# A change to a kernel

A Trainium2 kernel in Tile for eight cores. Each change is traced through the code before it is run; then its result is given, and at the end why.

## The inputs

From the reference program:

~~~python
kernel_name = 'mk_prb_d1_jaxref_r4_43d43f'
_drawn_inputs = setup_float32
def setup_float32(seed: int=0):
    np.random.seed(seed)
    _w = jnp.asarray
    def _L0_attn_setup():
        import jax, jax.numpy as jnp
        import numpy as np
        DIM = 256
        B, S = (4, 1024)
        key = jax.random.key(0)
        ks = jax.random.split(key, 7)
        s = 1.0 / np.sqrt(DIM)
        return {'x': jax.random.normal(ks[0], (B, S, DIM), dtype=jnp.float32), 'wq': jax.random.uniform(ks[1], (DIM, DIM), minval=-s, maxval=s, dtype=jnp.float32), 'bq': jax.random.uniform(ks[2], (DIM,), minval=-s, maxval=s, dtype=jnp.float32), 'wk': jax.random.uniform(ks[3], (DIM, DIM), minval=-s, maxval=s, dtype=jnp.float32), 'bk': jax.random.uniform(ks[4], (DIM,), minval=-s, maxval=s, dtype=jnp.float32), 'wv': jax.random.uniform(ks[5], (DIM, DIM), minval=-s, maxval=s, dtype=jnp.float32), 'bv': jax.random.uniform(ks[6], (DIM,), minval=-s, maxval=s, dtype=jnp.float32)}
    _L0_attn_in = _L0_attn_setup()
    def _L0_ffn_setup():
        import jax, jax.numpy as jnp
        import numpy as np
        ALPHA = 1.0
        key = jax.random.key(0)
        ks = jax.random.split(key, 7)
        B, S, IN, OUT = (8, 2048, 256, 256)
        RANK, DDIM, UDIM = (4, 100, 50)
        return {'hidden_states': jax.random.normal(ks[0], (B, S, IN), dtype=jnp.float32), 'W': jax.random.normal(ks[1], (OUT, IN), dtype=jnp.float32) * 0.02, 'b': jax.random.normal(ks[2], (OUT,), dtype=jnp.float32) * 0.02, 'lora_down': jax.random.normal(ks[3], (RANK, DDIM), dtype=jnp.float32) * 0.1, 'lora_up': jax.random.normal(ks[4], (UDIM, RANK), dtype=jnp.float32) * 0.1, 'down_aux': jax.random.normal(ks[5], (DDIM, IN), dtype=jnp.float32) * 0.03, 'up_aux': jax.random.normal(ks[6], (OUT, UDIM), dtype=jnp.float32) * 0.03}
    _L0_ffn_in = _L0_ffn_setup()
    _d = {'L0_attn_x': _L0_attn_in['x'], 'L0_attn_wq': _L0_attn_in['wq'], 'L0_attn_bq': _L0_attn_in['bq'], 'L0_attn_wk': _L0_attn_in['wk'], 'L0_attn_bk': _L0_attn_in['bk'], 'L0_attn_wv': _L0_attn_in['wv'], 'L0_attn_bv': _L0_attn_in['bv'], 'L0_ffn_W': _L0_ffn_in['W'], 'L0_ffn_b': _L0_ffn_in['b'], 'L0_ffn_lora_down': _L0_ffn_in['lora_down'], 'L0_ffn_lora_up': _L0_ffn_in['lora_up'], 'L0_ffn_down_aux': _L0_ffn_in['down_aux'], 'L0_ffn_up_aux': _L0_ffn_in['up_aux']}
    _x0 = _d['L0_attn_x']
    _d['L0_attn_x'] = jax.random.normal(jax.random.fold_in(jax.random.key(0), 1), (8, 1024, 256), dtype=_x0.dtype)
    del _x0
    return _d
def setup_float32(seed=0):
    import zlib
    import numpy as np
    out = dict(_drawn_inputs(seed))
    spreads = {}
    factors = {'L0_attn_wq': 4.408,
     'L0_attn_bq': 8.0,
     'L0_attn_wk': 4.331,
     'L0_attn_bk': 64.0,
     'L0_ffn_b': 2.923,
     'L0_ffn_lora_down': 2.965,
     'L0_ffn_lora_up': 3.319,
     'L0_ffn_down_aux': 3.093,
     'L0_ffn_up_aux': 3.071,
     'L0_attn_bv': 3.235}
    for name, (base, spread) in spreads.items():
        noise = np.random.default_rng([zlib.crc32(name.encode()), seed]).standard_normal(out[name].shape)
        drawn = base * np.exp(spread * noise) if base else spread * noise
        out[name] = jnp.asarray(drawn.astype(out[name].dtype))
    for name, factor in factors.items():
        out[name] = (out[name] * factor).astype(out[name].dtype)
    return out
def setup_inputs():
    return {k: jnp.asarray(v).astype(jnp.bfloat16) for k, v in setup_float32(0).items()}
~~~

## The kernel

This version passes the check below.

~~~python
import concourse.bass as bass
import concourse.tile as tile
from concourse import mybir
from concourse.libnrt import PhysicalAddress, get_dma_mask_from_physical, logical_to_physical_core_id
from concourse.kernels.custom_comms.mesh import tile_mesh_allgather_device
from concourse.masks import make_identity
BF = mybir.dt.bfloat16
F32 = mybir.dt.float32
ACT = mybir.ActivationFunctionType
ALU = mybir.AluOpType
AX = mybir.AxisListType
ET = mybir.EngineType
NT = 8
D = 256
def input_shard_spec():
    return {"L0_attn_x": (("core_a", "core_b", "hbm"), None, None)}
def _route(arm, src_rank, dst_rank):
    first = arm.logical - arm.logical % 8
    src = logical_to_physical_core_id(first + src_rank, arm.node_id_4, trn_type="TRN2")
    dst = logical_to_physical_core_id(first + dst_rank, arm.node_id_4, trn_type="TRN2")
    pa = PhysicalAddress.from_phys(dst, node_id=arm.node_id_4)
    return pa, get_dma_mask_from_physical(src, dst)
CHUNKS = ((0, 2), (2, 2), (4, 2), (6, 1), (7, 1))
SHIFT = 24.0
FP = 16
INV_LO, INV_HI = 1e-20, 1e25
def kernel(tc, ins, outs):
    nc = tc.nc
    x, out = ins["L0_attn_x"], outs[0]
    with (
        tc.tile_pool(name="const", bufs=1) as cp,
        tc.tile_pool(name="work", bufs=3) as wp,
        tc.tile_pool(name="ps", bufs=8, space=bass.MemoryType.PSUM) as ps,
    ):
        x_sb = cp.tile([128, NT, D], BF, name="x_sb")
        w = {n: cp.tile([128, 2, D], BF, name=n) for n in ("L0_attn_wq", "L0_attn_wk", "L0_attn_wv", "L0_ffn_W")}
        wq, wk, wv, wf = w.values()
        bq = cp.tile([128, 2], BF, name="bq")
        ldT = cp.tile([100, 4], BF, name="ldT")
        da = cp.tile([100, D], BF, name="da")
        lu = cp.tile([50, 4], BF, name="lu")
        ua = cp.tile([128, 2, 50], BF, name="ua")
        bvb = cp.tile([128, 2, D], BF, name="bvb")
        bb = cp.tile([128, D], F32, name="bb")
        ident = cp.tile([128, 128], BF, name="ident")
        warm = cp.tile([128, 512], BF, name="warm")
        eps = cp.tile([128, 1], F32, name="eps")
        shift = cp.tile([128, 1], F32, name="shift")
        stats = cp.tile([128, NT, 6], F32, name="stats")
        mv = cp.tile([128, NT, 2], F32, name="mv")
        lnv = cp.tile([128, NT], F32, name="lnv")
        rstd = cp.tile([128, NT], F32, name="rstd")
        xn = cp.tile([128, NT, D], BF, name="xn")
        xnT = cp.tile([128, 2, NT * 128], BF, name="xnT")
        A = cp.tile([128, 2, D], BF, name="A")
        cb = cp.tile([128, 2], F32, name="cb")
        GT = cp.tile([128, 2, NT * 128], BF, name="GT")
        wvT = cp.tile([128, 2, D], BF, name="wvT")
        weT = cp.tile([128, 2, D], BF, name="weT")
        uaT = cp.tile([50, D], BF, name="uaT")
        lr = cp.tile([128, 2, D], BF, name="lr")
        V = cp.tile([128, NT, D + 8], BF, name="V")
        R = cp.tile([128, NT, D], F32, name="R")
        PT = [cp.tile([128, NT, n * 128], BF, name=f"PT{c}") for c, (_, n) in enumerate(CHUNKS)]
        rl = cp.tile([128, NT], F32, name="rl")
        ge = cp.tile([128, NT], F32, name="ge")
        good = cp.tile([128, NT], BF, name="good")
        ones = cp.tile([128, FP], BF, name="ones")
        count = cp.tile([FP, 1], F32, name="count")
        counts = cp.tile([FP, 8], F32, name="counts")
        total_good = cp.tile([FP, 1], F32, name="total_good")
        bad = cp.tile([FP, 1], mybir.dt.int32, name="bad")
        recv = [cp.tile([128, 7, D], BF, name=f"recv{t}") for t in range(NT - 1)]
        near = cp.tile([128, 3, D], BF, name="near")
        far = cp.tile([128, 4, D], BF, name="far")
        o_sb = [cp.tile([128, D], BF, name=f"o{t}") for t in range(NT)]
        out_v = out.rearrange("r (p t) d -> t p r d", p=128)
        def load(eng, tile, name, pat=None, **kw):
            src = ins[name]
            eng.dma_start(out=tile, in_=src.rearrange(pat, **kw) if pat else src[:, :])
        def stat(t):
            nc.vector.bn_stats(stats[:, t], x_sb[:, t])
        def aggr(t):
            nc.vector.bn_aggr(mv[:, t], stats[:, t])
        def rs(h):
            ts = slice(2 * h, 2 * h + 2)
            nc.scalar.activation(lnv[:, ts], mv[:, ts, 1], ACT.Ln, bias=eps[:])
            yield
            nc.scalar.activation(rstd[:, ts], lnv[:, ts], ACT.Exp, scale=-0.5)
            yield
        def norm(t, eng):
            eng.tensor_scalar(xn[:, t], x_sb[:, t], mv[:, t, 0:1], rstd[:, t : t + 1], ALU.subtract, ALU.mult)
        pts = {}
        def trans(t):
            h, u = divmod(t, 2)
            if u == 0:
                pts[h] = ps.tile([128, 2, 2, 128], BF, name="pt", tag="ps")
            for c in range(2):
                nc.tensor.transpose(pts[h][:, c, u], xn[:, t, c * 128 : (c + 1) * 128], ident[:])
        def evac(h, copy):
            copy(xnT[:, :, h * 256 : (h + 1) * 256], pts[h][:].rearrange("p c t s -> p c (t s)"))
        def make_a():
            pa = ps.tile([128, 512], F32, name="pa", tag="ps")
            for i in range(2):
                for oc in range(2):
                    nc.tensor.matmul(
                        pa[:, i * D : (i + 1) * D], wq[:, oc, i * 128 : (i + 1) * 128], wk[:, oc], start=oc == 0, stop=oc == 1
                    )
            nc.scalar.activation(A[:].rearrange("p c o -> p (c o)"), pa[:], ACT.Copy, scale=1.0 / 16)
        def make_cb():
            pcb = ps.tile([128, 512], F32, name="pcb", tag="ps")
            for j in range(2):
                for oc in range(2):
                    nc.tensor.matmul(
                        pcb[:, j : j + 1], wk[:, oc, j * 128 : (j + 1) * 128], bq[:, oc : oc + 1], start=oc == 0, stop=oc == 1
                    )
            nc.scalar.activation(cb[:], pcb[:, :2], ACT.Copy, scale=1.0 / 16)
        def make_wvT():
            pw = ps.tile([128, 2, 2, 128], F32, name="pw", tag="ps")
            for ic in range(2):
                for oc in range(2):
                    nc.tensor.matmul(pw[:, ic, oc], wv[:, oc, ic * 128 : (ic + 1) * 128], ident[:], start=True, stop=True)
            nc.scalar.copy(wvT[:].rearrange("p c o -> p (c o)"), pw[:].rearrange("p c o i -> p (c o i)"))
        def make_weT():
            pu = ps.tile([128, 2, 128], BF, name="pu", tag="ps")
            for oc in range(2):
                nc.tensor.transpose(pu[:50, oc], ua[:, oc], ident[:])
            yield
            nc.scalar.copy(uaT[:], pu[:50].rearrange("p c o -> p (c o)"))
            yield
            pw = ps.tile([128, 512], F32, name="pw", tag="ps")
            for ic in range(2):
                isl = slice(ic * 128, (ic + 1) * 128)
                for oc in range(2):
                    nc.tensor.matmul(
                        pw[:, ic * D + oc * 128 : ic * D + (oc + 1) * 128], wf[:, oc, isl], ident[:], start=oc + ic == 0, stop=False, skip_group_check=True
                    )
            pl = ps.tile([128, 512], F32, name="pl", tag="ps")
            nc.tensor.matmul(pl[:4, :D], ldT[:], da[:], start=True, stop=True)
            nc.tensor.matmul(pl[:4, D:], lu[:], uaT[:], start=True, stop=True)
            yield
            nc.scalar.copy(lr[:4].rearrange("p c o -> p (c o)"), pl[:4, :])
            yield
            for ic in range(2):
                isl = slice(ic * 128, (ic + 1) * 128)
                nc.tensor.matmul(pw[:, ic * D : (ic + 1) * D], lr[:, 0, isl], lr[:, 1], start=False, stop=True, skip_group_check=True)
            yield
            nc.scalar.copy(weT[:].rearrange("p c o -> p (c o)"), pw[:])
            yield
        def make_g(c):
            cs = slice(c * 256, (c + 1) * 256)
            pg = ps.tile([128, 512], F32, name="pg", tag="ps")
            for j in range(2):
                for i in range(2):
                    nc.tensor.matmul(pg[:, j * 256 : (j + 1) * 256], A[:, i, j * 128 : (j + 1) * 128], xnT[:, i, cs], start=i == 0, stop=i == 1)
            yield
            nc.scalar.activation(GT[:, 0, cs], pg[:, :256], ACT.Identity, bias=cb[:, 0:1])
            if c == 0:
                yield
            if c < 2:
                nc.scalar.activation(GT[:, 1, cs], pg[:, 256:], ACT.Identity, bias=cb[:, 1:2])
            else:
                nc.vector.tensor_scalar(GT[:, 1, cs], pg[:, 256:], cb[:, 1:2], None, ALU.add)
            yield
        def scores(c, *units):
            t0, n = CHUNKS[c]
            cs = slice(t0 * 128, (t0 + n) * 128)
            for u in units:
                ks = range(u * 4 // n, (u + 1) * 4 // n)
                s = ps.tile([128, 4 // n, n * 128], F32, name="s", tag="ps")
                for k in ks:
                    for j in range(2):
                        nc.tensor.matmul(s[:, k - ks[0]], xnT[:, j, k * 128 : (k + 1) * 128], GT[:, j, cs], start=j == 0, stop=j == 1)
                nc.scalar.activation(PT[c][:, ks[0] : ks[-1] + 1], s[:], ACT.Exp, bias=shift[:])
        def value(h):
            pv = ps.tile([128, 2, D], F32, name="pv", tag="ps")
            for u in range(2):
                t = 2 * h + u
                for i in range(2):
                    nc.tensor.matmul(pv[:, u], xnT[:, i, t * 128 : (t + 1) * 128], wvT[:, i], start=i == 0, stop=i == 1)
            yield
            nc.vector.tensor_add(V[:, 2 * h : 2 * h + 2, :D], pv[:], bb[:].unsqueeze(1).broadcast_to([128, 2, D]))
            yield
        def ffn(t):
            pf = ps.tile([128, 512], F32, name="pf", tag="ps")
            for i in range(2):
                nc.tensor.matmul(pf[:, :D], xnT[:, i, t * 128 : (t + 1) * 128], weT[:, i], start=i == 0, stop=i == 1)
            nc.vector.tensor_add(R[:, t], pf[:, :D], x_sb[:, t])
        with (
            tc.manual_schedule(engines={ET.PE, ET.Activation, ET.DVE, ET.Pool, ET.SP}),
            tc.collective(replica_groups=[list(range(8))], shared_outs=[r[:] for r in (*recv, near, far, counts)], sems=NT + 3) as cc,
        ):
            def attend(t):
                c = max(i for i, (t0, _) in enumerate(CHUNKS) if t0 <= t)
                u = t - CHUNKS[c][0]
                po = ps.tile([128, 512], F32, name="po", tag="ps")
                for k in range(NT):
                    nc.tensor.matmul(
                        po[:, : D + 1], PT[c][:, k, u * 128 : (u + 1) * 128], V[:, k, : D + 1], start=k == 0, stop=k == NT - 1
                    )
                nc.vector.reciprocal(rl[:, t : t + 1], po[:, D : D + 1])
                nc.vector.scalar_tensor_tensor(o_sb[t][:], po[:, :D], rl[:, t : t + 1], R[:, t], ALU.mult, ALU.add)
                for arm in tc.SwitchCoreId([ET.Pool, ET.SP], n=128):
                    rank = arm.logical % 8
                    if rank == 0:
                        if t == 0:
                            cc.wait_entry_barrier(synchronizes=[])
                        nc.sync.dma_start(out=out_v[t, :, 0], in_=o_sb[t][:])
                        groups = ((1, 8, cc.sems[t]),) if t < NT - 1 else ((1, 4, cc.sems[t]), (4, 8, cc.sems[NT + 1]))
                        for lo, hi, sem in groups:
                            total = sum(_route(arm, r, 0)[1].bit_count() for r in range(lo, hi))
                            dst = recv[t][:] if t < NT - 1 else (near if lo == 1 else far)[:]
                            cc.wait_inc(sem, total, acquire=[dst])
                            nc.sync.dma_start(out=out_v[t, :, lo:hi], in_=dst)
                    else:
                        pa, mask = _route(arm, rank, 0)
                        if t < NT - 1:
                            dst, sem = recv[t][:, rank - 1], cc.sems[t]
                        elif rank < 4:
                            dst, sem = near[:, rank - 1], cc.sems[t]
                        else:
                            dst, sem = far[:, rank - 4], cc.sems[NT + 1]
                        cc.remote_dma(
                            dst,
                            o_sb[t][:],
                            remote_sem=sem,
                            pid=pa.pnc,
                            routing_id=pa.rid,
                            dma_engine_mask=mask,
                            local_sem=cc.sems[NT],
                        )
            nc.scalar.preload_act_table_set("natural_log_exp_and_others")
            xr = x.rearrange("b (p t) d -> p (b t) d", p=128)
            def load_x(lo):
                nc.sync.dma_start(out=x_sb[:, lo : lo + 2], in_=xr[:, lo : lo + 2])
            load_x(0), load_x(2)
            load(nc.sync, wq[:], "L0_attn_wq", "(c p) i -> p c i", p=128)
            load(nc.sync, wk[:], "L0_attn_wk", "(c p) i -> p c i", p=128)
            load_x(4), load_x(6)
            load(nc.sync, wv[:], "L0_attn_wv", "(c p) i -> p c i", p=128)
            load(nc.sync, bq[:], "L0_attn_bq", "(c p) -> p c", p=128)
            nc.sync.dma_start(out=bvb[:, 0], in_=ins["L0_attn_bv"][:].unsqueeze(0).broadcast_to([128, D]))
            nc.sync.dma_start(out=bvb[:, 1], in_=ins["L0_ffn_b"][:].unsqueeze(0).broadcast_to([128, D]))
            load(nc.sync, wf[:], "L0_ffn_W", "(c p) i -> p c i", p=128)
            make_identity(nc, ident[:])
            nc.gpsimd.memset(V[:, :, D : D + 1], 1.0)
            load(nc.gpsimd, ua[:], "L0_ffn_up_aux", "(c p) u -> p c u", p=128)
            load(nc.gpsimd, ldT[:], "L0_ffn_lora_down", "r d -> d r")
            load(nc.gpsimd, da[:], "L0_ffn_down_aux")
            load(nc.gpsimd, lu[:], "L0_ffn_lora_up")
            nc.gpsimd.tensor_add(bb[:], bvb[:, 0], bvb[:, 1])
            nc.vector.memset(warm[:], 0.0)
            nc.gpsimd.memset(lr[:], 0.0)
            nc.gpsimd.memset(ones[:], 1.0)
            nc.vector.memset(eps[:], 1e-5)
            nc.vector.memset(shift[:], -SHIFT)
            dummy = ps.tile([128, 512], F32, name="dummy", tag="ps")
            for _ in range(8):
                nc.tensor.matmul(dummy[:], warm[:, :128], warm[:], start=True, stop=True)
            r0, r1, r2, r3 = map(rs, range(4))
            g0, g1, g2, g3 = map(make_g, range(4))
            v0, v1, v2, v3 = map(value, range(4))
            we = make_weT()
            stat(0), stat(1), aggr(0), aggr(1)
            next(r0), next(r0)
            stat(2), stat(3), aggr(2), aggr(3)
            next(r1), next(r1)
            make_a()
            norm(0, nc.vector), norm(1, nc.vector)
            trans(0), trans(1)
            stat(4)
            make_cb()
            norm(2, nc.vector), norm(3, nc.vector)
            evac(0, nc.vector.tensor_copy)
            next(we), next(we)
            make_wvT()
            stat(5), aggr(4), aggr(5)
            trans(2), trans(3)
            next(r2)
            evac(1, nc.vector.tensor_copy)
            next(g0), next(g0), next(r2), next(g0)
            next(we)
            next(v0)
            stat(6), stat(7)
            norm(4, nc.vector), norm(5, nc.vector)
            aggr(6), aggr(7)
            next(r3)
            scores(0, 0)
            trans(4), trans(5)
            evac(2, nc.vector.tensor_copy)
            next(r3)
            scores(0, 1)
            norm(6, nc.vector), norm(7, nc.vector)
            next(g1)
            next(v1)
            trans(6), trans(7)
            evac(3, nc.vector.tensor_copy)
            next(g1)
            next(v0), next(v1)
            next(we)
            scores(0, 2, 3)
            next(we)
            next(v2), next(v2)
            next(v3), next(v3)
            next(we)
            scores(1, 0, 1)
            next(g2), next(g2)
            ffn(0)
            attend(0)
            scores(1, 2, 3)
            ffn(1)
            attend(1)
            scores(2, 0)
            ffn(2)
            attend(2)
            scores(2, 1)
            next(g3), next(g3)
            ffn(3)
            attend(3)
            scores(2, 2, 3)
            ffn(4)
            attend(4)
            scores(3, 0, 1)
            ffn(5)
            attend(5)
            scores(4, 0)
            ffn(6)
            attend(6)
            scores(4, 1)
            ffn(7)
            attend(7)
            nc.vector.tensor_scalar(ge[:], rl[:], INV_LO, None, ALU.is_ge)
            nc.vector.scalar_tensor_tensor(good[:], rl[:], INV_HI, ge[:], ALU.is_le, ALU.mult)
            pg = ps.tile([128, 512], F32, name="pgood", tag="ps")
            nc.tensor.matmul(pg[:FP, :NT], ones[:], good[:], start=True, stop=True)
            nc.vector.tensor_reduce(count[:], pg[:FP, :NT], AX.X, ALU.add)
            cc.remote_dma_broadcast_einops(
                counts[:].unsqueeze(2), count[:], remote_sem=cc.sems[NT + 2], repeat="R p f -> S p R f"
            )
            cc.wait_inc(cc.sems[NT + 2], 16, acquire=[counts[:]])
            for arm in tc.SwitchCoreId([ET.Pool], n=128):
                rank = arm.logical % 8
                if rank:
                    sent = NT * _route(arm, rank, 0)[1].bit_count()
                    cc.wait_inc(cc.sems[NT], sent, acquire_for_writing=[o[:] for o in o_sb], block_collective=True)
            nc.vector.tensor_reduce(total_good[:], counts[:], AX.X, ALU.add)
            nc.vector.tensor_scalar(bad[:], total_good[:], 8 * NT * 128 - 0.5, None, ALU.is_lt)
        verdict = nc.values_load(bad[0:1, 0:1], min_val=0, max_val=1)
        with tc.If(verdict > 0):
            o_all = cp.tile([128, NT, D], BF, name="o_all")
            every = cp.tile([128, 8, NT * D], BF, name="every")
            for t in range(NT):
                qs = slice(t * 128, (t + 1) * 128)
                ss = [ps.tile([128, 512], F32, name="se", tag="ps") for _ in range(2)]
                mx = wp.tile([128, 2], F32, name="mx")
                nm = wp.tile([128, 1], F32, name="nm")
                for n in range(2):
                    for j in range(2):
                        nc.tensor.matmul(ss[n][:], GT[:, j, qs], xnT[:, j, n * 512 : (n + 1) * 512], start=j == 0, stop=j == 1)
                    nc.vector.tensor_reduce(mx[:, n : n + 1], ss[n][:], AX.X, ALU.max)
                nc.vector.tensor_reduce(nm[:], mx[:], AX.X, ALU.max, negate=True)
                P = wp.tile([128, 1024], BF, name="P")
                l = wp.tile([128, 2], F32, name="l")
                for n in range(2):
                    nc.scalar.activation(P[:, n * 512 : (n + 1) * 512], ss[n][:], ACT.Exp, bias=nm[:], accum_out=l[:, n : n + 1])
                pt = ps.tile([128, 8, 128], BF, name="pte", tag="ps")
                for k in range(NT):
                    nc.tensor.transpose(pt[:, k], P[:, k * 128 : (k + 1) * 128], ident[:])
                PTe = wp.tile([128, 8, 128], BF, name="PTe")
                nc.vector.tensor_copy(PTe[:], pt[:])
                po = ps.tile([128, 512], F32, name="poe", tag="ps")
                for k in range(NT):
                    nc.tensor.matmul(po[:, :D], PTe[:, k], V[:, k, :D], start=k == 0, stop=k == NT - 1)
                ri = wp.tile([128, 1], F32, name="ri")
                nc.vector.tensor_reduce(ri[:], l[:], AX.X, ALU.add)
                nc.vector.reciprocal(ri[:], ri[:])
                nc.vector.scalar_tensor_tensor(o_all[:, t], po[:, :D], ri[:], R[:, t], ALU.mult, ALU.add)
            tile_mesh_allgather_device(
                tc, every[:], o_all[:].rearrange("p t d -> p (t d)"), "R p f -> S p R f", replica_groups=[list(range(8))]
            )
            nc.sync.dma_start(out=out.rearrange("r (p t) d -> p r (t d)", p=128), in_=every[:])
~~~

## The check

Each version is built for the chip and then run in the instruction-level simulator with its race detector on. The run must end, and the outputs must be finite and agree with the reference within bounds. A version can fail by a data race, a semaphore race, a deadlock, NaN or inf, wrong values, a read of memory that it has not written, or a refusal by the build. The simulator fills memory that was never written with NaN and refuses most reads of bytes that still belong to an earlier tile. Tile gives a tile its slot at its first write; tiles of one tag take their slots in the order in which the code first writes them, while other ready work may be reordered; a deadlock over slots is found when the kernel is built. The race detector takes semaphore waits and drains, with what follows from them, as order. Queue order serves between TensorE's matmuls and transposes, except in the row-tile case below; on another engine it does not order a compute instruction's write after an earlier compute instruction's read, whatever the distance. It also counts as data races, when nothing orders them, two engines on one PSUM bank and 32-partition quadrant, reads included; two matmuls from different row tiles of one tiling mode into one bank and quadrant; and two Pool instructions in which different Q7 cores both read or both write the same 16 partitions, the cores being counted from each operand's start partition. A wait on an engine's compute instruction covers its earlier compute instructions. Most reads of SBUF or PSUM bytes last written under another tensor's name are refused, padding included.

## Change 1, to the kernel above

~~~diff
--- before.py
+++ after.py
@@ -12,8 +12,15 @@
 ET = mybir.EngineType
 NT = 8
 D = 256
+CO = D // 8
 def input_shard_spec():
-    return {"L0_attn_x": (("core_a", "core_b", "hbm"), None, None)}
+    cores = ("core_a", "core_b", "hbm")
+    return {
+        "L0_attn_x": (cores, None, None),
+        "L0_attn_wv": (cores, None),
+        "L0_ffn_W": (cores, None),
+        "L0_ffn_up_aux": (cores, None),
+    }
 def _route(arm, src_rank, dst_rank):
     first = arm.logical - arm.logical % 8
     src = logical_to_physical_core_id(first + src_rank, arm.node_id_4, trn_type="TRN2")
@@ -33,13 +40,12 @@
         tc.tile_pool(name="ps", bufs=8, space=bass.MemoryType.PSUM) as ps,
     ):
         x_sb = cp.tile([128, NT, D], BF, name="x_sb")
-        w = {n: cp.tile([128, 2, D], BF, name=n) for n in ("L0_attn_wq", "L0_attn_wk", "L0_attn_wv", "L0_ffn_W")}
-        wq, wk, wv, wf = w.values()
+        wq = cp.tile([128, 2, D], BF, name="wq")
+        wk = cp.tile([128, 2, D], BF, name="wk")
+        ww = cp.tile([128, D], BF, name="ww")
         bq = cp.tile([128, 2], BF, name="bq")
-        ldT = cp.tile([100, 4], BF, name="ldT")
-        da = cp.tile([100, D], BF, name="da")
-        lu = cp.tile([50, 4], BF, name="lu")
-        ua = cp.tile([128, 2, 50], BF, name="ua")
+        lora = cp.tile([128, 2 * 128 + D + CO], BF, name="lora")
+        ldT, lu, da, uaT = lora[:, :128], lora[:, 128:256], lora[:, 256 : 256 + D], lora[:, 256 + D :]
         bvb = cp.tile([128, 2, D], BF, name="bvb")
         bb = cp.tile([128, D], F32, name="bb")
         ident = cp.tile([128, 128], BF, name="ident")
@@ -55,10 +61,9 @@
         A = cp.tile([128, 2, D], BF, name="A")
         cb = cp.tile([128, 2], F32, name="cb")
         GT = cp.tile([128, 2, NT * 128], BF, name="GT")
-        wvT = cp.tile([128, 2, D], BF, name="wvT")
-        weT = cp.tile([128, 2, D], BF, name="weT")
-        uaT = cp.tile([50, D], BF, name="uaT")
-        lr = cp.tile([128, 2, D], BF, name="lr")
+        lr = cp.tile([128, D + CO], BF, name="lr")
+        myT = cp.tile([128, 2, 2 * CO], BF, name="myT")
+        allT = cp.tile([128, 8, 2, 2 * CO], BF, name="allT")
         V = cp.tile([128, NT, D + 8], BF, name="V")
         R = cp.tile([128, NT, D], F32, name="R")
         PT = [cp.tile([128, NT, n * 128], BF, name=f"PT{c}") for c, (_, n) in enumerate(CHUNKS)]
@@ -115,37 +120,27 @@
                         pcb[:, j : j + 1], wk[:, oc, j * 128 : (j + 1) * 128], bq[:, oc : oc + 1], start=oc == 0, stop=oc == 1
                     )
             nc.scalar.activation(cb[:], pcb[:, :2], ACT.Copy, scale=1.0 / 16)
-        def make_wvT():
-            pw = ps.tile([128, 2, 2, 128], F32, name="pw", tag="ps")
+        def make_w():
+            pl = ps.tile([128, 512], F32, name="pl", tag="ps")
+            nc.tensor.matmul(pl[:, :D], ldT, da, start=True, stop=True)
+            nc.tensor.matmul(pl[:, D : D + CO], lu, uaT, start=True, stop=True)
+            yield
+            nc.scalar.copy(lr[:], pl[:, : D + CO])
+            yield
+            pw = ps.tile([128, 2, 2 * CO], F32, name="pw", tag="ps")
             for ic in range(2):
-                for oc in range(2):
-                    nc.tensor.matmul(pw[:, ic, oc], wv[:, oc, ic * 128 : (ic + 1) * 128], ident[:], start=True, stop=True)
-            nc.scalar.copy(wvT[:].rearrange("p c o -> p (c o)"), pw[:].rearrange("p c o i -> p (c o i)"))
-        def make_weT():
-            pu = ps.tile([128, 2, 128], BF, name="pu", tag="ps")
-            for oc in range(2):
-                nc.tensor.transpose(pu[:50, oc], ua[:, oc], ident[:])
-            yield
-            nc.scalar.copy(uaT[:], pu[:50].rearrange("p c o -> p (c o)"))
-            yield
-            pw = ps.tile([128, 512], F32, name="pw", tag="ps")
+                nc.tensor.matmul(pw[:, ic], ww[:, ic * 128 : (ic + 1) * 128], ident[:, : 2 * CO], start=ic == 0, stop=False, skip_group_check=True)
             for ic in range(2):
-                isl = slice(ic * 128, (ic + 1) * 128)
-                for oc in range(2):
-                    nc.tensor.matmul(
-                        pw[:, ic * D + oc * 128 : ic * D + (oc + 1) * 128], wf[:, oc, isl], ident[:], start=oc + ic == 0, stop=False, skip_group_check=True
-                    )
-            pl = ps.tile([128, 512], F32, name="pl", tag="ps")
-            nc.tensor.matmul(pl[:4, :D], ldT[:], da[:], start=True, stop=True)
-            nc.tensor.matmul(pl[:4, D:], lu[:], uaT[:], start=True, stop=True)
-            yield
-            nc.scalar.copy(lr[:4].rearrange("p c o -> p (c o)"), pl[:4, :])
-            yield
-            for ic in range(2):
-                isl = slice(ic * 128, (ic + 1) * 128)
-                nc.tensor.matmul(pw[:, ic * D : (ic + 1) * D], lr[:, 0, isl], lr[:, 1], start=False, stop=True, skip_group_check=True)
-            yield
-            nc.scalar.copy(weT[:].rearrange("p c o -> p (c o)"), pw[:])
+                nc.tensor.matmul(pw[:, ic, CO:], lr[:, ic * 128 : (ic + 1) * 128], lr[:, D:], start=False, stop=True, skip_group_check=True)
+            yield
+            nc.vector.tensor_copy(myT[:], pw[:])
+            cc.remote_dma_broadcast_einops(
+                allT[:].rearrange("p r c o -> p r (c o)"),
+                myT[:].rearrange("p c o -> p (c o)"),
+                remote_sem=cc.sems[NT + 3],
+                repeat="R p f -> S p R f",
+            )
+            cc.wait_inc(cc.sems[NT + 3], 16, acquire=[allT[:]])
             yield
         def make_g(c):
             cs = slice(c * 256, (c + 1) * 256)
@@ -177,18 +172,18 @@
             for u in range(2):
                 t = 2 * h + u
                 for i in range(2):
-                    nc.tensor.matmul(pv[:, u], xnT[:, i, t * 128 : (t + 1) * 128], wvT[:, i], start=i == 0, stop=i == 1)
+                    nc.tensor.matmul(pv[:, u], xnT[:, i, t * 128 : (t + 1) * 128], allT[:, :, i, :CO], start=i == 0, stop=i == 1)
             yield
             nc.vector.tensor_add(V[:, 2 * h : 2 * h + 2, :D], pv[:], bb[:].unsqueeze(1).broadcast_to([128, 2, D]))
             yield
         def ffn(t):
             pf = ps.tile([128, 512], F32, name="pf", tag="ps")
             for i in range(2):
-                nc.tensor.matmul(pf[:, :D], xnT[:, i, t * 128 : (t + 1) * 128], weT[:, i], start=i == 0, stop=i == 1)
+                nc.tensor.matmul(pf[:, :D], xnT[:, i, t * 128 : (t + 1) * 128], allT[:, :, i, CO:], start=i == 0, stop=i == 1)
             nc.vector.tensor_add(R[:, t], pf[:, :D], x_sb[:, t])
         with (
             tc.manual_schedule(engines={ET.PE, ET.Activation, ET.DVE, ET.Pool, ET.SP}),
-            tc.collective(replica_groups=[list(range(8))], shared_outs=[r[:] for r in (*recv, near, far, counts)], sems=NT + 3) as cc,
+            tc.collective(replica_groups=[list(range(8))], shared_outs=[r[:] for r in (*recv, near, far, counts, allT)], sems=NT + 4) as cc,
         ):
             def attend(t):
                 c = max(i for i, (t0, _) in enumerate(CHUNKS) if t0 <= t)
@@ -233,24 +228,24 @@
             xr = x.rearrange("b (p t) d -> p (b t) d", p=128)
             def load_x(lo):
                 nc.sync.dma_start(out=x_sb[:, lo : lo + 2], in_=xr[:, lo : lo + 2])
+            nc.vector.memset(warm[:], 0.0)
+            nc.vector.memset(lora[:], 0.0)
+            nc.gpsimd.memset(ww[64:128], 0.0)
             load_x(0), load_x(2)
             load(nc.sync, wq[:], "L0_attn_wq", "(c p) i -> p c i", p=128)
             load(nc.sync, wk[:], "L0_attn_wk", "(c p) i -> p c i", p=128)
+            load(nc.scalar, ww[:CO], "L0_attn_wv")
+            load(nc.scalar, ww[CO : 2 * CO], "L0_ffn_W")
+            load(nc.scalar, da[:100], "L0_ffn_down_aux")
             load_x(4), load_x(6)
-            load(nc.sync, wv[:], "L0_attn_wv", "(c p) i -> p c i", p=128)
             load(nc.sync, bq[:], "L0_attn_bq", "(c p) -> p c", p=128)
             nc.sync.dma_start(out=bvb[:, 0], in_=ins["L0_attn_bv"][:].unsqueeze(0).broadcast_to([128, D]))
             nc.sync.dma_start(out=bvb[:, 1], in_=ins["L0_ffn_b"][:].unsqueeze(0).broadcast_to([128, D]))
-            load(nc.sync, wf[:], "L0_ffn_W", "(c p) i -> p c i", p=128)
             make_identity(nc, ident[:])
             nc.gpsimd.memset(V[:, :, D : D + 1], 1.0)
-            load(nc.gpsimd, ua[:], "L0_ffn_up_aux", "(c p) u -> p c u", p=128)
-            load(nc.gpsimd, ldT[:], "L0_ffn_lora_down", "r d -> d r")
-            load(nc.gpsimd, da[:], "L0_ffn_down_aux")
-            load(nc.gpsimd, lu[:], "L0_ffn_lora_up")
-            nc.gpsimd.tensor_add(bb[:], bvb[:, 0], bvb[:, 1])
-            nc.vector.memset(warm[:], 0.0)
-            nc.gpsimd.memset(lr[:], 0.0)
+            load(nc.gpsimd, ldT[:100, :4], "L0_ffn_lora_down", "r d -> d r")
+            load(nc.gpsimd, lu[:50, :4], "L0_ffn_lora_up")
+            load(nc.gpsimd, uaT[:50], "L0_ffn_up_aux", "o u -> u o")
             nc.gpsimd.memset(ones[:], 1.0)
             nc.vector.memset(eps[:], 1e-5)
             nc.vector.memset(shift[:], -SHIFT)
@@ -260,7 +255,7 @@
             r0, r1, r2, r3 = map(rs, range(4))
             g0, g1, g2, g3 = map(make_g, range(4))
             v0, v1, v2, v3 = map(value, range(4))
-            we = make_weT()
+            we = make_w()
             stat(0), stat(1), aggr(0), aggr(1)
             next(r0), next(r0)
             stat(2), stat(3), aggr(2), aggr(3)
@@ -273,37 +268,34 @@
             norm(2, nc.vector), norm(3, nc.vector)
             evac(0, nc.vector.tensor_copy)
             next(we), next(we)
-            make_wvT()
             stat(5), aggr(4), aggr(5)
             trans(2), trans(3)
             next(r2)
             evac(1, nc.vector.tensor_copy)
             next(g0), next(g0), next(r2), next(g0)
-            next(we)
-            next(v0)
+            next(we), next(we)
+            next(g1)
             stat(6), stat(7)
             norm(4, nc.vector), norm(5, nc.vector)
             aggr(6), aggr(7)
-            next(r3)
+            next(r3), next(r3)
             scores(0, 0)
             trans(4), trans(5)
             evac(2, nc.vector.tensor_copy)
-            next(r3)
+            next(g1)
             scores(0, 1)
             norm(6, nc.vector), norm(7, nc.vector)
-            next(g1)
-            next(v1)
             trans(6), trans(7)
+            nc.gpsimd.tensor_add(bb[:], bvb[:, 0], bvb[:, 1])
+            scores(1, 0)
             evac(3, nc.vector.tensor_copy)
-            next(g1)
-            next(v0), next(v1)
-            next(we)
-            scores(0, 2, 3)
-            next(we)
+            scores(0, 2)
+            next(v0), next(v0)
+            next(v1), next(v1)
+            scores(0, 3)
             next(v2), next(v2)
+            scores(1, 1)
             next(v3), next(v3)
-            next(we)
-            scores(1, 0, 1)
             next(g2), next(g2)
             ffn(0)
             attend(0)
~~~

### Trace

1. Hunks in order.
   - `CO = D // 8` is 32. `input_shard_spec` now also splits `L0_attn_wv`, `L0_ffn_W` and `L0_ffn_up_aux` by rows.
   - Tiles `ww` [128,256] and `lora` [128,544] replace `wv`, `wf`, `ua`, `ldT`, `da`, `lu` and `uaT`.
   - `lr` becomes [128,288]; `myT` [128,2,64] and `allT` [128,8,2,64] replace `wvT` and `weT`.
   - `make_w` replaces `make_wvT` and `make_weT`: PSUM tiles `pl` and `pw`, a broadcast, and `cc.sems[NT + 3]`.
   - `value` and `ffn` read `allT[:, :, i, :CO]` and `allT[:, :, i, CO:]`.
   - `shared_outs` gains `allT`; `sems=NT + 4`.
   - Setup: the DVE memset of `warm` moves up, one of `lora` is added, a Pool `memset(ww[64:128], 0.0)` is added, three loads go to the scalar queue, the `lr` memset goes, and the `bb` add moves.
   - The schedule of `we`, `g1`, `r3`, `scores` and `value` is rearranged.

2. Shard shapes. wv and W go from (256,256) to (32,256), and up_aux from (256,50) to (32,50). `ww[:CO]` and `ww[CO : 2 * CO]` are 32 rows each, and `uaT[:50]` with "o u -> u o" is [50,32]. All three agree with their sources.

3. Are all bytes of `ww` and `lora` written before being read? `ww` rows 0-31 and 32-63 come from DMA, rows 64-127 from the Pool memset. `lora` is zeroed whole on DVE, then rows 0-99 of `da` (columns 256:512), `ldT[:100, :4]`, `lu[:50, :4]` and `uaT[:50]` (columns 512:544) are loaded over it. These are accesses to the same tile, so Tile makes the loads wait for the memset. Every byte has a writer under its own name.

4. `make_w`, first stage. `pl[:, :D]` = `ldT`ᵀ·`da`: rows 0-3 carry the down product, the others are zero. `pl[:, D : D + CO]` = `lu`ᵀ·`uaT`, rows 0-3 again. The second `start=True` clears bits in the bank but leaves data, as the Trainium skill's PSUM page states, and nothing accumulates on the first group. `lr` copies columns 0:288, all written on 128 partitions, so the removed `lr` memset leaves no gap.

5. Second stage: do the accumulation flags hold in one bank? `pw` is 512 bytes per partition. ic=0 has `start=True` and writes columns 0-63. ic=1 has no start, finds columns 64-127 with clear bits, and overwrites. Then `pw[:, ic, CO:]` at columns 32-63 and 96-127 finds bits set and adds the LoRA term. Columns 0-31 and 64-95 stay wvᵀ. All outputs span 128 partitions on full row tiles, so no row-tile pair arises. The arithmetic is right.

6. Gather layout. `allT[p, r, c, o]` receives `myT[p, c, o]` from rank r. `allT[:, :, i, :CO]` is [128,8,32] with steps 128 and 1, enumerating r·32+o, which is the global output channel if rank r holds shard r. The existing output assembly, from rank r to `out_v[..., r, :]`, rests on that same mapping for x. The moving operand has 256 elements per partition against a 256-column output `pv[:, u]`. Whether the builder insists on equal dims rather than equal counts is not printed.

7. Semaphores. `sems=NT + 4` gives indices 0-11, and `sems[11]` has a single user. The wait is for 16, as for `counts`, over the same eight-way pattern; the helper's count per source is not printed. Every core issues its broadcast before its wait, and, the entry barrier apart, the broadcast needs only local work (`pl`, `lr`, `pw`, `myT`), so no circular wait between cores appears. `myT` is never rewritten, so the outgoing read has no later writer. How the entry barrier is applied by the broadcast, and whether rank 0's later `wait_entry_barrier` is a harmless repeat, is in code left out.

8. Generator counts. `we` has four yields and gets 2+2 nexts, so the acquire of `allT` is traced before `next(v0)`. g1 has two yields (no extra one for c=1) and gets two nexts, the second before `scores(1, 0)`. r3 gets both before `norm(6, ...)`. v0 to v3 get two each before `attend(0)`. `scores(0, 2)` reads tiles 4 and 5 after `evac(2, ...)`, and `scores(0, 3)` reads 6 and 7 after `evac(3, ...)`. PT0 has units 0, 1, 2, 3 before `attend(0)`; PT1 has units 0 and 1, with 2 and 3 still following.

9. PSUM slots. `pl` and `pw` are each released within the `we` calls. The most live at once in code order is two of eight, for instance `pg` of g1 plus `s` or `pts`. In code order no ninth tile is needed, so no slot deadlock. `bb` is written by the Pool add before `value` reads it; that add sits behind a possible Pool wait for the gather, which delays it but closes no cycle.

10. The added Pool instruction and its neighbours. The line is `nc.gpsimd.memset(ww[64:128], 0.0)`, the first Pool compute instruction of the setup. The next Pool work is `make_identity(nc, ident[:])`, then `nc.gpsimd.memset(V[:, :, D : D + 1], 1.0)`. Which Q7 cores write which partitions? Under the check, cores are counted from the operand's start partition. For `ww[64:128]`, core 0 writes partitions 64-79, core 1 80-95, core 2 96-111 and core 3 112-127. For `ident` or `V`, starting at 0, core 4 writes 64-79, core 5 80-95, core 6 96-111 and core 7 112-127. So different cores write the same groups of 16 partitions.

11. Does anything order the pair? The tiles differ, so Tile's tracking has no dependency from `ww` to `ident` or `V`, and no wait is called for. The Trainium skill's GPSIMD page says consecutive Pool instructions are not a barrier between cores: each core begins the next as soon as its own share ends. Cores 4 to 7 have no share of the `ww` memset and may start on `ident` at once. A wait inside `make_identity` on its own earlier Pool instruction would cover later ones, `V` included, but not its first Pool write. If its fill runs elsewhere, its first Pool instruction or the `V` memset meets the same fate.

12. Could the rule need shared bytes? It names "both read", and two reads of one byte would be no hazard of content, so it is about the partitions. In the version before, every printed Pool compute operand (`V[...]`, `lr[:]`, `ones[:]`, `bb[:]`, `bvb[...]`) starts at partition 0, so this is the first shifted one. The finding stands.

13. Other places, briefly. `ident[:, : 2 * CO]` is a legal 64-column moving operand. The scalar queue's loads carry no cast. DVE reads `pw` as its one PSUM input. No fault there.

14. Weighing. Arithmetic, layout, generator order and slots hold. The fault that shows is the unordered Pool pair: the `ww[64:128]` memset against the first full-height Pool write after it, on any schedule that keeps the written order. Unprinted entry-barrier handling is a lesser risk. The forecast is a data race reported between Pool instructions.

Verdict before the run: it fails with a data race (chance of passing: 27 in 100).

### Result

The version passed the check.

## Why change 1 passed

A near version was refused by the build:

~~~text
ValueError: I-238 (InstTensorCopy): ins[0], tensor 'pl_235', is in PSUM, which the Pool engine (nc.gpsimd) cannot read or write, and the compiler refuses it. Issue this instruction on nc.vector or nc.scalar, or give it a tensor in SBUF
~~~

From that version to this one:

~~~diff
--- before.py
+++ after.py
@@ -126,5 +126,5 @@
             nc.tensor.matmul(pl[:, D : D + CO], lu, uaT, start=True, stop=True)
             yield
-            nc.gpsimd.tensor_copy(lr[:], pl[:, : D + CO])
+            nc.scalar.copy(lr[:], pl[:, : D + CO])
             yield
             pw = ps.tile([128, 2, 2 * CO], F32, name="pw", tag="ps")
@@ -134,5 +134,5 @@
                 nc.tensor.matmul(pw[:, ic, CO:], lr[:, ic * 128 : (ic + 1) * 128], lr[:, D:], start=False, stop=True, skip_group_check=True)
             yield
-            nc.gpsimd.tensor_copy(myT[:], pw[:])
+            nc.vector.tensor_copy(myT[:], pw[:])
             cc.remote_dma_broadcast_einops(
                 allT[:].rearrange("p r c o -> p r (c o)"),
~~~

The near version's message states the rule, and the Trainium skill's PSUM page agrees: Pool cannot read PSUM. There `nc.gpsimd.tensor_copy(lr[:], pl[:, : D + CO])` read `pl`, and the build named it. Here `nc.scalar.copy(lr[:], pl[:, : D + CO])` reads it. The second copy, from `pw`, is now `nc.vector.tensor_copy(myT[:], pw[:])`; the message does not name it, and a build with that copy alone on Pool is not run.

The values hold because unused rows are zero. `nc.vector.memset(lora[:], 0.0)` clears what the LoRA loads leave, so all 128 rows and 288 columns of `lr` are finite. `nc.gpsimd.memset(ww[64:128], 0.0)` keeps NaN from meeting the zeros of `ident`. In `pw`, only ic=0 starts; the second write finds clear bits, and the LoRA products then add.

The gather holds because eight senders add 2 each to `cc.sems[NT + 3]`, giving 16. The wait with `acquire=[allT[:]]` holds later reads of `allT`, and executes nothing on Pool.

The Pool memset passed beside `make_identity`. The check counts partitions and not bytes, so separate tiles alone do not explain the pass. Most likely something orders the two, but the printed code does not show what.

On a chip. No chip run of this version is shown, and a pass in the simulator leaves that open.

The trace in hindsight. The forecast went wrong at step 11. In step 10, different cores do serve partitions 64-127 in `nc.gpsimd.memset(ww[64:128], 0.0)` and in a write that starts at 0, so that count stands. Step 12 read the rule as the check words it, by partitions. Its "The finding stands" and the verdict in step 14 rest on step 11, which treated the missing tile dependency as proof that no order existed.

Step 9 spoke of "a possible Pool wait for the gather". There is none: the `wait_inc` on `cc.sems[NT + 3]` has no `block_collective=True`, so it only declares a gain. Step 7 left the count per source open; it is 2 from each of eight senders.

Step 13 checked the read of `pw` on DVE, but not the engine of the `pl` copy, which is where the near version failed.

To carry over. When small copies move between engines, check that each one reading PSUM is on VectorE or ScalarE. Before forecasting a race between Pool instructions with different start partitions, check what orders them; a missing tile dependency does not show that nothing does.
